# Layer 0: row maxima of the adjacency computed block by block inside the attention phase instead of all in the projection phase

A Trainium2 kernel in raw Bass, reviewed for correctness before it was run.

## The reference

~~~python
import numpy as np
import jax
import jax.numpy as jnp
def _softmax(x, axis=-1):
    return jax.nn.softmax(x, axis=axis)
def _gelu(x):
    return jax.nn.gelu(x, approximate=True)
def _silu(x):
    return jax.nn.silu(x)
def _sigmoid(x):
    return jax.nn.sigmoid(x)
def _layernorm(x, axis=-1, eps=1e-5):
    m = jnp.mean(x, axis=axis, keepdims=True)
    v = jnp.var(x, axis=axis, keepdims=True)
    return (x - m) / jnp.sqrt(v + eps)
def _scatter_add(tgt, idx, src, axis=0):
    return tgt.at[idx].add(src)
def _segment_sum(src, seg, n):
    return jax.ops.segment_sum(src, seg, n)
kernel_name = 'mk_adj_preln_d2_adj_512_b33270'
def setup_inputs(seed: int = 0):
    np.random.seed(seed)
    _w = jnp.asarray
    def _rec_inputs():
        import jax
        import jax.numpy as jnp
        _gk = jax.random.key(seed)
        x = -0.0005207 + 1.001 * jax.random.normal(jax.random.fold_in(_gk, 1), (4096, 512), jnp.float32)
        _a = jax.random.bernoulli(jax.random.fold_in(_gk, 2), 0.00195312, (4096, 4096))
        _a = jnp.logical_or(_a, jnp.swapaxes(_a, -1, -2))
        _a = jnp.logical_or(_a, jnp.eye(4096, dtype=bool))
        _af = _a.astype(jnp.float32)
        _af = _af * jax.random.uniform(jax.random.fold_in(_gk, 3), (4096, 4096), jnp.float32, 0.05, 1e+09)
        adj = _af
        return x, adj
    x, adj = _rec_inputs()
    def _L0_gnn_setup():
        import jax, jax.numpy as jnp
        import numpy as np
        N, IN_DIM, H, D = (4096, 512, 8, 64)
        NEG = -1000000000.0
        key = jax.random.key(seed)
        k1, k2, k3, k4, k5, k6 = jax.random.split(key, 6)
        data = jax.random.normal(k1, (N, IN_DIM), dtype=jnp.float32)
        r = jax.random.uniform(k2, (N, N), dtype=jnp.float32)
        connectivity = jnp.where(r < 0.05, 0.0, NEG).astype(jnp.float32)
        lim_w = float(np.sqrt(6.0 / (IN_DIM + H * D)))
        W = jax.random.uniform(k3, (H * D, IN_DIM), jnp.float32, -lim_w, lim_w)
        b = jnp.zeros((H * D,), jnp.float32)
        lim_p = float(np.sqrt(6.0 / (H * D + 1)))
        src_proj = jax.random.uniform(k4, (1, H, D), jnp.float32, -lim_p, lim_p)
        trg_proj = jax.random.uniform(k5, (1, H, D), jnp.float32, -lim_p, lim_p)
        return {'data': data, 'connectivity': connectivity, 'W': W, 'b': b, 'src_proj': src_proj, 'trg_proj': trg_proj}
    _L0_gnn_all = _L0_gnn_setup()
    _L0_gnn_in = {k: v for k, v in _L0_gnn_all.items() if k in ('W', 'b', 'src_proj', 'trg_proj', )}
    del _L0_gnn_all
    def _L1_gnn_setup():
        import jax, jax.numpy as jnp
        import numpy as np
        N = 4096
        INPUT_DIM = 512
        KEY_DIM = 64
        OUT_DIM = 512
        N_HEADS = 8
        def _xavier_normal(key, shape, gain):
            fan_in, fan_out = (shape[-2], shape[-1])
            std = gain * (2.0 / (fan_in + fan_out)) ** 0.5
            return jax.random.normal(key, shape, dtype=jnp.float32) * std
        key = jax.random.key(seed)
        kx, ka, kk, kq, kv, ko = jax.random.split(key, 6)
        gain = 2.0 ** 0.5
        node_matrix = jax.random.normal(kx, (N, INPUT_DIM), dtype=jnp.float32)
        adjacency_matrix = jax.random.randint(ka, (N, N), 0, 2).astype(jnp.float32)
        Wks = _xavier_normal(kk, (N_HEADS, INPUT_DIM, KEY_DIM), gain)
        Wqs = _xavier_normal(kq, (N_HEADS, INPUT_DIM, KEY_DIM), gain)
        Wvs = _xavier_normal(kv, (N_HEADS, INPUT_DIM, KEY_DIM), gain)
        Wo = _xavier_normal(ko, (N_HEADS, KEY_DIM, OUT_DIM), gain)
        return {'node_matrix': node_matrix, 'adjacency_matrix': adjacency_matrix, 'Wks': Wks, 'Wqs': Wqs, 'Wvs': Wvs, 'Wo': Wo}
    _L1_gnn_all = _L1_gnn_setup()
    _L1_gnn_in = {k: v for k, v in _L1_gnn_all.items() if k in ('Wks', 'Wqs', 'Wvs', 'Wo', )}
    del _L1_gnn_all
    return {
        "x": x,
        "adj": adj,
        "L0_gnn_W": _L0_gnn_in["W"],
        "L0_gnn_b": _L0_gnn_in["b"],
        "L0_gnn_src_proj": _L0_gnn_in["src_proj"],
        "L0_gnn_trg_proj": _L0_gnn_in["trg_proj"],
        "L1_gnn_Wks": _L1_gnn_in["Wks"],
        "L1_gnn_Wqs": _L1_gnn_in["Wqs"],
        "L1_gnn_Wvs": _L1_gnn_in["Wvs"],
        "L1_gnn_Wo": _L1_gnn_in["Wo"],
    }
def reference(x, adj, L0_gnn_W, L0_gnn_b, L0_gnn_src_proj, L0_gnn_trg_proj, L1_gnn_Wks, L1_gnn_Wqs, L1_gnn_Wvs, L1_gnn_Wo):
    import jax
    import jax.numpy as jnp
    def _L0_gnn_ref(data, connectivity, W, b, src_proj, trg_proj):
        import jax, jax.numpy as jnp
        import numpy as np
        N, IN_DIM, H, D = (4096, 512, 8, 64)
        NEG = -1000000000.0
        data1 = (data @ W.T + b).reshape(N, H, D)
        src = jnp.einsum('nhd,xhd->nh', data1, src_proj)
        trg = jnp.einsum('nhd,xhd->nh', data1, trg_proj)
        e = src.T[:, :, None] + trg.T[:, None, :]
        e = jnp.where(e >= 0, e, 0.01 * e)
        e = e + connectivity[None, :, :]
        scores = jax.nn.softmax(e, axis=-1)
        out = jnp.einsum('hnm,hmd->hnd', scores, data1.transpose(1, 0, 2))
        out = out.transpose(1, 0, 2).reshape(N, H * D)
        return out
    def _L1_gnn_ref(node_matrix, adjacency_matrix, Wks, Wqs, Wvs, Wo):
        import jax, jax.numpy as jnp
        import numpy as np
        N = 4096
        INPUT_DIM = 512
        KEY_DIM = 64
        OUT_DIM = 512
        N_HEADS = 8
        def _xavier_normal(key, shape, gain):
            fan_in, fan_out = (shape[-2], shape[-1])
            std = gain * (2.0 / (fan_in + fan_out)) ** 0.5
            return jax.random.normal(key, shape, dtype=jnp.float32) * std
        n = adjacency_matrix.shape[0]
        adj = jnp.maximum(adjacency_matrix, jnp.eye(n, dtype=adjacency_matrix.dtype))
        keys = jnp.einsum('nj,hjk->hnk', node_matrix, Wks)
        queries = jnp.einsum('nj,hjk->hnk', node_matrix, Wqs)
        values = jnp.einsum('nj,hjk->hnk', node_matrix, Wvs)
        key_dim = Wks.shape[-1]
        atts = jnp.einsum('hqk,hmk->hqm', queries, keys) / key_dim ** 0.5
        atts = atts - 1e+16 * (1.0 - adj)[None, :, :]
        atts = jax.nn.softmax(atts, axis=-1)
        return jnp.einsum('hqm,hmk,hko->qo', atts, values, Wo)
    h = jnp.maximum(_layernorm(x, axis=-1), 0.0)
    x = x + _L0_gnn_ref(h, adj, L0_gnn_W, L0_gnn_b, L0_gnn_src_proj, L0_gnn_trg_proj)
    h = jnp.maximum(_layernorm(x, axis=-1), 0.0)
    x = x + _L1_gnn_ref(h, adj, L1_gnn_Wks, L1_gnn_Wqs, L1_gnn_Wvs, L1_gnn_Wo)
    return x
_drawn_inputs = setup_inputs
def setup_inputs(seed=0):
    import zlib
    import numpy as np
    out = dict(_drawn_inputs(seed))
    spreads = {'L0_gnn_b': (0.0, 0.1)}
    factors = {}
    for name, (base, spread) in spreads.items():
        noise = np.random.default_rng([zlib.crc32(name.encode()), seed]).standard_normal(out[name].shape)
        drawn = base * np.exp(spread * noise) if base else spread * noise
        out[name] = jnp.asarray(drawn.astype(out[name].dtype))
    for name, factor in factors.items():
        out[name] = (out[name] * factor).astype(out[name].dtype)
    return out
~~~

## The kernel before

This version passed the check below.

Parts that the change does not touch are left out, as marked.

~~~python
import math
from contextlib import ExitStack
import concourse.bass as bass
from concourse import mybir
F32 = mybir.dt.float32
F16 = mybir.dt.float16
BF16 = mybir.dt.bfloat16
ALU = mybir.AluOpType
ACT = mybir.ActivationFunctionType
AX = mybir.AxisListType
P = 128
N = 4096
F = 512
H = 8
D = 64
HP = H // 2
NT = N // P
KC = F // P
QB = 512
NB = N // QB
SUB = QB // P
EPS = 1e-5
G_RING = 8
P_RING = 8
DEN = 32
QUAD = P // DEN
QK_SCALE = 256.0
W_SCALE = 256.0
H_SCALE = 16.0
TERMS = ((0, 0), (0, 1), (1, 0))
C_ROW = 4096.0
CREDIT = 2 * HP * NT
T_FLOOR = -70.0
VK = 2 * D + 2
VL = D + 2
def wait_apart(eng, sem, value, passed):
    eng.wait_ge(sem, value)
    eng.sem_inc(passed, 1)
def layer0_project(nc, T, DR):
    with ExitStack() as ctx:
        def sb(name, shape, dt=F32):
            return ctx.enter_context(nc.sbuf_tensor(name, shape, dt))
        def pb(name, shape, dt=F32):
            return ctx.enter_context(nc.psum_tensor(name, shape, dt))
        def sem(name):
            return ctx.enter_context(nc.semaphore("a_" + name))
        rows = [sb(f"a_rows{s}", [P, N]) for s in range(SUB)]
        xg = sb("a_xg", [P, SUB, F])
        h = sb("a_h", [P, SUB, F])
# ... lines 50 to 58 left out
        bp = sb("a_bp", [2 * H, 1])
        stats = sb("a_stats", [P, SUB, 6])
        mv = sb("a_mv", [P, SUB, 2])
        std = sb("a_std", [P, SUB])
        rstd = sb("a_rstd", [P, SUB])
        nmr = sb("a_nmr", [P, SUB])
        eps = sb("a_eps", [P, 1])
        st = sb("a_st", [2 * H, QB])
        r_sb = sb("a_r", [H, QB])
        am_row = sb("a_am_row", [NT, P])
        tc = sb("a_tc", [P, SUB, H])
        tz = sb("a_tz", [P, SUB, H])
        w = sb("a_w", [P, SUB, H])
        tp = [pb(f"a_tp{i}", [P, QB]) for i in range(2)]
        vp = [pb(f"a_vp{i}", [P, F]) for i in range(SUB)]
        stp = pb("a_stp", [2 * H, QB])
        small = pb("a_small", [P, 3, P])
        tq = small[:, 0, 0:SUB * 2 * H].rearrange("p (s k) -> p s k", s=SUB)
        setup, amp = small[:, 1, 0:KC * 2 * H], small[0:NT, 2, :]
        s_passed = sem("waits_passed")
        s_w = sem("w_in")
        s_row = [sem(f"row_in{s}") for s in range(SUB)]
        s_x = [sem(f"x_in{s}") for s in range(SUB)]
        s_rank = sem("row_ranked")
        s_wh = sem("weights_high")
        s_ws = sem("weights_split")
        s_hTh = sem("hT_high")
        s_tc = sem("t_clamped")
# ... lines 87 to 96 left out
        s_stp = sem("st_psum")
        s_st = sem("st")
        s_tq = sem("t_columns")
        s_wv = sem("wv")
        s_r = sem("r")
        s_rout = sem("r_stored")
        s_vp = sem("v_psum")
        s_v = sem("v_done")
        s_vw = sem("v_weighted")
        s_amp = sem("amax_transposed")
        s_am = sem("amax_row")
        s_amout = sem("amax_stored")
        block = ctx.enter_context(nc.Block())
        @block.sync
        def _(sp):
            sp.dma_start(T["identf"][:, :], DR["identf"]).then_inc(s_w, 16)
            sp.dma_start(T["identb"][:, :], DR["identb"]).then_inc(s_w, 16)
            sp.dma_start(wT[:, :, :], DR["W0T"].rearrange("(c p) n -> p c n", p=P)).then_inc(s_w, 16)
            sp.dma_start(wn[:, :, :], DR["W0"].rearrange("(c p) n -> p c n", p=P)).then_inc(s_w, 16)
            sp.dma_start(pj[:, :, :], DR["proj"].rearrange("(c p) n -> p c n", p=P)).then_inc(s_w, 16)
            sp.dma_start(bcol[:, :], DR["bcol"]).then_inc(s_w, 16)
            sp.dma_start(bias[:, :], DR["b"].partition_broadcast(P)).then_inc(s_w, 16)
            sp.sem_inc(s_rank, SUB)
            with sp.Fori(0, NB) as g:
                for s in range(SUB):
                    sp.wait_ge(s_rank, g * SUB + (s + 1))
                    sp.dma_start(rows[s][:, :], DR["adj"][bass.ds(g * QB + s * P, P), :]).then_inc(s_row[s], 16)
            sp.wait_ge(s_am, 1)
            sp.dma_start(DR["amax"].rearrange("(t p) -> t p", p=P), am_row[:, :]).then_inc(s_amout, 16)
            sp.wait_ge(s_amout, 16)
        def load_x(pool, g):
            for s in range(SUB):
                wait_apart(pool, s_h, g * SUB + (s + 1), s_passed)
                pool.dma_start(xg[:, s, :], DR["x"][bass.ds(g * QB + s * P, P), :]).then_inc(s_x[s], 16)
        def in_blocks(eng, body):
            with eng.Fori(0, NB - 1) as g:
                body(g, False)
            body(NB - 1, True)
        @block.gpsimd
        def _(pool):
            pool.memset(eps[:, :], EPS).then_inc(s_eps, 1)
            pool.sem_inc(s_h, SUB)
            load_x(pool, 0)
            pool.memset(T["V"][:, :, :, D:D + 2], 0.0).then_inc(s_vw, 1)
            def weigh_v(g, s):
                pool.wait_ge(s_v, g * SUB + (s + 1 + SUB))
                rows = T["V"][:, bass.ds(g * SUB + s, 1), :, :].rearrange("p a h k -> p (a h) k")
                nc.gpsimd.tensor_tensor(rows[:, :, 0:D], rows[:, :, 0:D], w[:, s, :].unsqueeze(2).to_broadcast([P, H, D]),
                                        ALU.mult).then_inc(s_vw, 1)
            def body(g, last):
                if not last:
                    load_x(pool, g + 1)
                pool.wait_ge(s_wv, g * 4 + 8)
# ... lines 150 to 153 left out
        def _(dve):
            dve.wait_ge(s_set, 1)
            nc.vector.tensor_copy(wpj[:, :, :], setup.rearrange("p (c k) -> p c k", c=KC)).then_inc(s_setc, 1)
            dve.wait_ge(s_set, 2)
            nc.vector.tensor_copy(bp[:, :], setup[0:2 * H, 0:1]).then_inc(s_setc, 1)
            dve.wait_ge(s_wh, 1)
            nc.vector.scalar_tensor_tensor(out=wS[:, 1, :, :], in0=wT[:, :, :], scalar=W_SCALE, in1=wS[:, 0, :, :],
# ... lines 161 to 167 left out
            def aggregate(g):
                wait_apart(dve, s_chain, g * (SUB + 1) + SUB, s_passed)
                for s in range(SUB):
                    nc.vector.bn_aggr(mv[:, s, :], stats[:, s, :]).then_inc(s_mv, 1)
            def norm(g):
                dve.wait_ge(s_std, g + 1)
                nc.vector.reciprocal(rstd[:, :], std[:, :]).then_inc(s_chain, 1)
                dve.wait_ge(s_chain, g * (SUB + 1) + (SUB + 1))
                nc.vector.scalar_tensor_tensor(out=nmr[:, :], in0=mv[:, :, 0], scalar=-1.0, in1=rstd[:, :],
                                               op0=ALU.mult, op1=ALU.mult).then_inc(s_norm, 1)
            def rank(g, s):
                dve.wait_ge(s_row[s], g * 16 + 16)
                nc.vector.reduce_max(T["amax"][:, bass.ds(g * SUB + s, 1)], rows[s][:, :], AX.X).then_inc(s_rank, 1)
            def store_v(g, s):
                dve.wait_ge(s_vp, g * SUB + (s + 1))
                rows = T["V"][:, bass.ds(g * SUB + s, 1), :, :].rearrange("p a h k -> p (a h) k")
                nc.vector.scalar_tensor_tensor(out=rows[:, :, 0:D], in0=vp[s][:, :].rearrange("p (h k) -> p h k", h=H),
                                               scalar=1.0 / (W_SCALE * H_SCALE),
                                               in1=bias[:, :].rearrange("p (h k) -> p h k", h=H),
                                               op0=ALU.mult, op1=ALU.add).then_inc(s_v, 1)
            def clamp_t(g):
                dve.wait_ge(s_tq, g + 1)
# ... lines 190 to 197 left out
            norm(0)
            def body(g, last):
                for c in range(KC):
                    dve.wait_ge(s_hTh, g * KC + (c + 1))
                    nc.vector.scalar_tensor_tensor(out=hT[:, 1, c, :], in0=tp[c % 2][:, :], scalar=H_SCALE, in1=hT[:, 0, c, :],
                                                   op0=ALU.mult, op1=ALU.subtract).then_inc(s_hT, 1)
                rank(g, 0)
                if not last:
                    for s in range(SUB):
                        bn(g + 1, s)
# ... lines 208 to 210 left out
                clamp_t(g)
                rank(g, 1)
                if not last:
                    norm(g + 1)
                store_v(g, 2)
                store_v(g, 3)
                rank(g, 2)
                rank(g, 3)
            in_blocks(dve, body)
            dve.wait_ge(s_amp, 1)
            nc.vector.tensor_copy(am_row[:, :], amp).then_inc(s_am, 1)
        @block.scalar
        def _(act):
            act.wait_ge(s_w, 16 * 7)
            nc.scalar.activation(wS[:, 0, :, :], wT[:, :, :], ACT.Copy, scale=W_SCALE).then_inc(s_wh, 1)
            act.wait_ge(s_setc, 2)
            nc.scalar.activation(wpjS[:, 0, :, :], wpj[:, :, :], ACT.Copy, scale=W_SCALE).then_inc(s_wh, 1)
            act.wait_ge(s_eps, 1)
            act.sem_inc(s_rout, 16)
            act.sem_inc(s_wv, 4)
            def root(g):
                act.wait_ge(s_mv, g * SUB + SUB)
# ... lines 233 to 239 left out
            relu(0)
            def body(g, last):
                for c in range(KC):
                    act.wait_ge(s_tp, g * KC + (c + 1))
# ... lines 244 to 250 left out
                act.wait_ge(s_r, g + 1)
                act.dma_start(DR["r"][:, bass.ds(g * QB, QB)], r_sb[:, :]).then_inc(s_rout, 16)
                act.wait_ge(s_tc, g * 2 + 2)
                nc.scalar.activation(T["u"][:, bass.ds(g * SUB, SUB), :], tc[:, :, :], ACT.Exp, scale=-0.99).then_inc(s_wv, 1)
                act.wait_ge(s_vw, g * SUB + 1)
                nc.scalar.activation(w[:, :, :], tz[:, :, :], ACT.Exp, scale=0.99).then_inc(s_wv, 1)
# ... lines 257 to 266 left out
        def _(pe):
# ... lines 268 to 280 left out
            pe.wait_ge(s_ws, 2)
            def body(g, last):
                for c in range(KC):
                    if c == 0:
                        pe.wait_ge(s_h, g * SUB + 2 * SUB)
                    pe.wait_ge(s_hT, g * KC + (c + 1))
                    for s in range(SUB):
                        mm = nc.tensor.transpose(tp[c % 2][:, s * P:(s + 1) * P], h[:, s, c * P:(c + 1) * P],
                                                 T["identf"][:, :])
                    mm.then_inc(s_tp, 1)
                pe.wait_ge(s_hT, g * KC + KC + 2)
                for c in range(KC):
                    for i, j in TERMS:
                        mm = nc.tensor.matmul(stp[:, :], wpjS[:, i, c, :], hT[:, j, c, :],
                                              start=(c == 0 and i == j == 0), stop=(c == KC - 1 and i == 1))
                mm.then_inc(s_stp, 1)
                for s in range(SUB):
                    pe.wait_ge(s_v, g * SUB + (s + 1))
                    for c in range(KC):
                        for i, j in TERMS:
                            mm = nc.tensor.matmul(vp[s][:, :], hT[:, i, c, s * P:(s + 1) * P], wS[:, j, c, :],
                                                  start=(c == 0 and i == j == 0), stop=(c == KC - 1 and i == 1))
                    mm.then_inc(s_vp, 1)
                    if s == 1:
                        wait_apart(pe, s_st, g + 1, s_passed)
                        for u in range(SUB):
                            mm = nc.tensor.transpose(tq[:, u, :], st[:, u * P:(u + 1) * P], T["identf"][0:2 * H, 0:2 * H])
                        mm.then_inc(s_tq, 1)
            in_blocks(pe, body)
            pe.wait_ge(s_rank, SUB + NT)
            nc.tensor.transpose(amp, T["amax"][:, :], T["identf"][:, :]).then_inc(s_amp, 1)
def layer0_attention(nc, T, DR):
    PAIR = 2
    LOADS = NT // PAIR
    STAGES = 4
    A_RING = 2
    P_STEPS = 2
    LIFTED = 1
    HV = H - LIFTED
    SHIFT_AHEAD = 3
    BANKS = HP + 1
    COPY_STEP, STORE_LOAD = 1, 9
    TURN_STEPS = (3, 5, 7, 9, 11)
    FIN_LAG = 2
    with ExitStack() as ctx:
        def sb(name, shape, dt=F32):
            return ctx.enter_context(nc.sbuf_tensor(name, shape, dt))
        def pb(name, shape, dt=F32):
            return ctx.enter_context(nc.psum_tensor(name, shape, dt))
        def sem(name):
            return ctx.enter_context(nc.semaphore("b_" + name))
        R = sb("b_R", [P, 2, H, QB])
        am = sb("b_am", [P, 2, QB])
        stage = sb("b_stage", [P, STAGES, PAIR, QB])
        PT = sb("b_P", [P, P_STEPS, H, QB])
        AS = sb("b_AS", [P, P_STEPS, QB])
        G = sb("b_G", [P, P_STEPS, LIFTED, QB])
        nu = sb("b_nu", [P, NT, LIFTED])
        oT = sb("b_oT", [P, BANKS, QB])
        rden = sb("b_rden", [P, SUB, HP, 2])
        o = sb("b_o", [P, 2, SUB, P])
        xg = sb("b_xg", [P, SUB, F])
        acc = [pb(f"b_acc{i}", [P, QB]) for i in range(HP)]
        den = pb("b_den", [P, QB])
        A = [pb(f"b_A{i}", [P, QB]) for i in range(A_RING)]
        turned = pb("b_turned", [P, QB])
        banks = [*acc, den]
        s_passed = sem("waits_passed")
        s_zero = sem("den_zeroed")
        s_am = [sem(f"amax_in{i}") for i in range(2)]
        s_R = [sem(f"r_in{i}") for i in range(2)]
        s_stage = [sem(f"adj_in{i}") for i in range(STAGES)]
        s_sub = sem("adj_shifted")
        s_exp = sem("adj_exp")
        s_expS = sem("adj_exp_sbuf")
# ... lines 356 to 358 left out
        s_P = sem("p_by_vector")
        s_Pp = sem("p_by_gpsimd")
        s_used = sem("p_used")
        s_copy = sem("acc_copied")
        s_turn = sem("acc_transposed")
        s_rd = sem("den_inverted")
        s_o = sem("o_scaled")
        s_fin = sem("x1_part_done")
        s_x = sem("x_in")
        s_out = sem("x1_stored")
        block = ctx.enter_context(nc.Block())
        def each_block(eng, body):
            body(0, 0, 0, True, False)
            with eng.Fori(0, NB // 2 - 1) as i:
                body(i * 2 + 1, i, 1, False, False)
                body(i * 2 + 2, i + 1, 0, False, False)
            body(NB - 1, NB // 2 - 1, 1, False, True)
        @block.sync
        def _(sp):
            def load_r(nb, par):
                sp.dma_start(am[:, par, :], DR["amax"][bass.ds(nb * QB, QB)].partition_broadcast(P)).then_inc(s_am[par], 16)
                for h in range(H):
                    sp.dma_start(R[:, par, h, :], DR["r"][h, bass.ds(nb * QB, QB)].partition_broadcast(P)).then_inc(s_R[par], 16)
            def load_a(nb, k):
                src = DR["adjT"][k * PAIR * P:(k + 1) * PAIR * P, bass.ds(nb * QB, QB)]
                sp.dma_start(stage[:, k % STAGES, :, :], src.rearrange("(m p) n -> p m n", p=P)).then_inc(s_stage[k % STAGES], 16)
            def store(nb):
                wait_apart(sp, s_fin, nb * HP + 2 * HP, s_passed)
                sp.dma_start(DR["x1"][bass.ds(nb * QB, QB), :].rearrange("(s p) f -> p s f", p=P), xg[:, :, :]).then_inc(s_out, 16)
                wait_apart(sp, s_out, nb * 16 + 16, s_passed)
            load_r(0, 0)
            def body(nb, half, par, first, last):
                for k in range(LOADS):
                    if not (first and k < STAGES):
                        wait_apart(sp, s_exp, nb * NT + (PAIR * (k - STAGES) + PAIR), s_passed)
                        wait_apart(sp, s_expS, nb * NT + (PAIR * (k - STAGES) + PAIR), s_passed)
                    load_a(nb, k)
                    if k == STAGES and not last:
                        if not first:
                            wait_apart(sp, s_sub, nb * NT, s_passed)
                            wait_apart(sp, s_P, nb * (NT * HV), s_passed)
                            wait_apart(sp, s_gap, nb * (NT * LIFTED), s_passed)
                        load_r(nb + 1, 1 - par)
                    if k == STORE_LOAD:
                        if not first:
                            store(nb - 1)
                        sp.dma_start(xg[:, :, :], DR["x"][bass.ds(nb * QB, QB), :].rearrange("(s p) f -> p s f", p=P)).then_inc(s_x, 16)
            each_block(sp, body)
            store(NB - 1)
        @block.gpsimd
        def _(pool):
            pool.sem_inc(s_fin, HP)
            def shift_adj(nb, half, par, m):
                if m == 0:
                    pool.wait_ge(s_am[par], half * 16 + 16)
                if m % PAIR == 0:
                    k = m // PAIR
                    pool.wait_ge(s_stage[k % STAGES], nb * (16 * LOADS // STAGES) + 16 * (k // STAGES + 1))
                tile = stage[:, m // PAIR % STAGES, m % PAIR, :]
                nc.gpsimd.tensor_tensor(tile, tile, am[:, par, :], ALU.subtract).then_inc(s_sub, 1)
            def add_o(nb, hp):
                if hp == 0:
# ... lines 421 to 424 left out
            def mask_lifted(nb, m, first):
# ... lines 426 to 428 left out
                for i in range(LIFTED):
                    pool.wait_ge(s_G, nb * (NT * LIFTED) + (m * LIFTED + i + 1))
                    nc.gpsimd.tensor_tensor(PT[:, m % P_STEPS, HV + i, :], G[:, m % P_STEPS, i, :], AS[:, m % P_STEPS, :],
                                            ALU.mult).then_inc(s_Pp, 1)
            def body(nb, half, par, first, last):
                for m in range(NT):
                    if m == 0:
# ... lines 436 to 446 left out
        def _(act):
            act.wait_ge(s_nu, 1)
            def exp_adj(nb, m, first):
                act.wait_ge(s_sub, nb * NT + (m + 1))
                if not (first and m < A_RING):
                    act.wait_ge(s_P, nb * (NT * HV) + (m - A_RING + 1) * HV)
# ... lines 453 to 467 left out
            def copy_acc(nb, b):
# ... lines 469 to 471 left out
                nc.scalar.activation(oT[:, b, :], banks[b][:, :], ACT.Copy).then_inc(s_copy, 1)
            def body(nb, half, par, first, last):
                for m in range(NT):
                    exp_adj(nb, m, first)
# ... lines 476 to 483 left out
        def _(dve):
            nc.vector.memset(den[:, :], 0.0).then_inc(s_zero, 1)
            dve.sem_inc(s_o, 1)
            nc.vector.tensor_scalar(nu[:, :, :], T["u"][:, :, HV:H], -1.0, None, ALU.mult).then_inc(s_nu, 1)
            def finish(nb, b):
                dve.wait_ge(s_turn, nb * BANKS + (b + 1 + BANKS))
                if b == 0:
                    view = turned[:, :].rearrange("p (s i j) -> p s i j", s=SUB, i=HP)
                    nc.vector.reciprocal(rden[:, :, :, :], view[:, :, :, 0:2]).then_inc(s_rd, 1)
                    return
                hp = b - 1
                dve.wait_ge(s_fin, nb * HP + (hp + 3))
                dve.wait_ge(s_rd, nb + 1)
                nc.vector.tensor_tensor(o[:, hp % 2, :, :].rearrange("p s (x d) -> p s x d", x=2),
                                        turned[:, :].rearrange("p (s x d) -> p s x d", s=SUB, x=2),
                                        rden[:, :, hp, :].unsqueeze(3).to_broadcast([P, SUB, 2, D]), ALU.mult).then_inc(s_o, 1)
            def body(nb, half, par, first, last):
                for m in range(NT):
                    if m == 0:
                        dve.wait_ge(s_R[par], half * (16 * H) + 16 * H)
                    dve.wait_ge(s_exp, nb * NT + (m + 1))
                    if not (first and m < P_STEPS):
                        dve.wait_ge(s_used, nb * NT + (m - P_STEPS + 1))
                    for h in range(HV):
                        nc.vector.scalar_tensor_tensor(out=PT[:, m % P_STEPS, h, :], in0=R[:, par, h, :],
                                                       scalar=T["u"][:, m, h:h + 1], in1=A[m % A_RING][:, :],
                                                       op0=ALU.max, op1=ALU.mult).then_inc(s_P, 1)
                    if not first and m - FIN_LAG in TURN_STEPS:
                        finish(nb - 1, TURN_STEPS.index(m - FIN_LAG))
            each_block(dve, body)
            for b in range(BANKS):
                finish(NB - 1, b)
        @block.tensor
        def _(pe):
            pe.wait_ge(s_zero, 1)
            pe.sem_inc(s_turn, BANKS)
            def turn(nb, b):
                pe.wait_ge(s_copy, nb * BANKS + BANKS)
# ... lines 522 to 525 left out
                for s in range(SUB):
                    mm = nc.tensor.transpose(turned[:, s * P:(s + 1) * P], oT[:, (b - 1) % BANKS, s * P:(s + 1) * P], T["identf"][:, :])
                mm.then_inc(s_turn, 1)
            def body(nb, half, par, first, last):
                for m in range(NT):
                    for h in range(H):
# ... lines 532 to 554 left out
def layer1_project(nc, T, DR):
    RING = 4
    UNSCALE = QK_SCALE / (W_SCALE * H_SCALE)
    PAIRS = 2 * HP
    with ExitStack() as ctx:
        def sb(name, shape, dt=F32):
            return ctx.enter_context(nc.sbuf_tensor(name, shape, dt))
        def pb(name, shape, dt=F32):
            return ctx.enter_context(nc.psum_tensor(name, shape, dt))
        def sem(name):
            return ctx.enter_context(nc.semaphore("c_" + name))
# ... lines 566 to 568 left out
        W = [sb(f"c_w{x}", [P, KC, F]) for x in "qkv"]
        WS = [sb(f"c_w{x}S", [P, 2, KC, F], F16) for x in "qkv"]
# ... lines 571 to 581 left out
        vp = [pb(f"c_vp{i}", [P, F]) for i in range(2)]
        s_passed = sem("waits_passed")
        s_w = sem("w_in")
        s_x = [sem(f"x_in{s}") for s in range(SUB)]
# ... lines 586 to 607 left out
        def _(sp):
# ... lines 609 to 613 left out
            with sp.Fori(0, NB) as g:
                for j in range(PAIRS):
                    sp.wait_ge(s_lo, g * PAIRS + (j + 1))
                    row, i, to = (j % HP) * P, j % RING, "qk"[j // HP]
                    for half, tile in (("h", hi), ("l", lo)):
                        sp.dma_start(DR[to + half][row:row + P, bass.ds(g * QB, QB)], tile[:, i, :]).then_inc(s_qout[i], 16)
                for s in range(SUB):
                    sp.wait_ge(s_v, g * SUB + (s + 3))
# ... lines 622 to 625 left out
            sp.wait_ge(s_vout, 16 * SUB * (NB + 1))
        def in_blocks(eng, body):
            with eng.Fori(0, NB - 1) as g:
                body(g, False)
            body(NB - 1, True)
        @block.gpsimd
        def _(pool):
# ... lines 633 to 637 left out
            with pool.Fori(0, NB) as g:
                for s in range(SUB):
                    wait_apart(pool, s_h, g * SUB + (s + 1), s_passed)
                    pool.dma_start(xg[:, s, :], DR["x1"][bass.ds(g * QB + s * P, P), :]).then_inc(s_x[s], 16)
        @block.vector
        def _(dve):
# ... lines 644 to 646 left out
            def aggregate(g):
                wait_apart(dve, s_chain, g * (SUB + 1) + SUB, s_passed)
                for s in range(SUB):
                    nc.vector.bn_aggr(mv[:, s, :], stats[:, s, :]).then_inc(s_mv, 1)
# ... lines 651 to 660 left out
            for i in range(3):
                dve.wait_ge(s_wh, i + 1)
                nc.vector.scalar_tensor_tensor(out=WS[i][:, 1, :, :], in0=W[i][:, :, :], scalar=W_SCALE, in1=WS[i][:, 0, :, :],
                                               op0=ALU.mult, op1=ALU.subtract).then_inc(s_ws, 1)
            def body(g, last):
                for c in range(KC):
                    dve.wait_ge(s_hTh, g * KC + (c + 1))
# ... lines 668 to 686 left out
        def _(act):
# ... lines 688 to 701 left out
            for s in range(SUB):
                relu(0, s)
            def body(g, last):
                for c in range(KC):
                    act.wait_ge(s_tp, g * KC + (c + 1))
# ... lines 707 to 722 left out
        def _(pe):
            pe.wait_ge(s_ws, 3)
            pe.sem_inc(s_hT, KC)
            pe.sem_inc(s_v, 2)
            def body(g, last):
                pe.wait_ge(s_h, g * SUB + 2 * SUB)
                for c in range(KC):
# ... lines 730 to 753 left out
def layer1_attention(nc, T, DR):
    TILES = 2 * HP * NT
    PAIR = 2 * NT
    STEPS = HP * NT
    LAG = 2
    F_RING, H_RING = 4, 8
    H_STEPS = H_RING // 2
    GROUPS = 4
    PER = NT // GROUPS
    MC = N // QB
    GUARDS = 2 * SUB * MC
    CW = 1024
    CH = N // CW
    CHUNKS = SUB * CH
    M1_USES = HP + SUB
    ROW_OPS = CH + 2
    MASK_OPS = 1 + SUB * ROW_OPS
    FIRST_G, LAST_G = 5, 29
    MT_STEP = 10
    K = D + 1
    COPY_STEP, NORM_STEP, TURN_STEP, BACK_STEP, WO_STEP, STORE_STEP = LAG, 3, 5, 7, 11, 28
    EXP_SCALE = 1.0 / (QK_SCALE * QK_SCALE * D ** 0.5)
    P_SHIFT = math.log(4096.0) / EXP_SCALE
    MASK_FLOOR = -32768.0 / EXP_SCALE
# ... lines 778 to 792 left out
    AHEAD = NT - MT_STEP
# ... lines 794 to 815 left out
    FIRST_C, LAST_C = (HP - 2) * NT + 20, (HP - 1) * NT + 5
    CHUNK_STEPS = [*range(FIRST_C, FIRST_C + CHUNKS - CH), *range(LAST_C, LAST_C + CH)]
    POOL_SLOTS = (0, 1, 2, 3)
    PER_RING = (F_RING - len(POOL_SLOTS), len(POOL_SLOTS))
    SPLITS = tuple(n * TILES // F_RING for n in PER_RING)
# ... lines 821 to 824 left out
    with ExitStack() as ctx:
        def sb(name, shape, dt=F32):
            return ctx.enter_context(nc.sbuf_tensor(name, shape, dt))
        def pb(name, shape, dt=F32):
            return ctx.enter_context(nc.psum_tensor(name, shape, dt))
        def sem(name):
            return ctx.enter_context(nc.semaphore("d_" + name))
        KA = sb("d_KA", [P, 2, 2, N], F16)
        KB = sb("d_KB", [P, 2, N], F16)
        V = sb("d_V", [P, NT, 2, VK], F16)
        QA = sb("d_QA", [P, 2, 2, QB], F16)
        QL = sb("d_QL", [P, 2, 2, QB], F16)
        MR = sb("d_MR", [P, SUB, N], BF16)
        MT = sb("d_MT", [P, NT, QB], BF16)
# ... lines 839 to 841 left out
        PF = sb("d_PF", [P, F_RING, QB])
        PH = sb("d_PH", [P, H_RING, QB], F16)
        PL = sb("d_PL", [P, H_RING, QB], F16)
# ... lines 845 to 861 left out
        misc0h = misc0[:, :].bitcast(BF16)
        s_passed = sem("waits_passed")
        s_const = sem("const_in")
        s_set = sem("constants_set")
# ... lines 866 to 898 left out
        def load_q(sp, par, hp, nb):
            for x in range(2):
                row = (2 * hp + x) * D
                for half in range(2):
                    sp.dma_start(QA[half * D:(half + 1) * D, par, x, :], DR["qh"][row:row + D, bass.ds(nb * QB, QB)]).then_inc(s_Q[par], 16)
                sp.dma_start(QL[0:D, par, x, :], DR["ql"][row:row + D, bass.ds(nb * QB, QB)]).then_inc(s_Q[par], 16)
        def load_kb(sp, hp, i):
            cols = slice(i * PER * P, (i + 1) * PER * P)
# ... lines 907 to 909 left out
        def load_v(sp, hp, i):
            rows = slice(i * PER * P, (i + 1) * PER * P)
            sp.dma_start(V[:, i * PER:(i + 1) * PER, :, :].rearrange("p m a n -> p m (a n)"),
                         DR["v1"][hp, rows, :].rearrange("(m p) k -> p m k", p=P)).then_inc(s_V[i], 16)
        def load_diagonals(sp, nb):
            for s in range(SUB):
                rows = bass.ds(nb * QB + s * P, P)
                sp.dma_start(dblk[:, s, :], DR["adj"][rows, bass.ds(nb * QB + s * P, P)]).then_inc(s_dblk, 16)
        def load_chunk(sp, nb, ci):
            s, c = divmod(ci, CH)
            sp.dma_start(stage[:, ci % 2, :], DR["adj"][bass.ds(nb * QB + s * P, P), c * CW:(c + 1) * CW]).then_inc(s_stage[ci % 2], 16)
        def chunk_done(ci):
            return 1 + ROW_OPS * (ci // CH) + ci % CH + 1
        @block.sync
        def _(sp):
# ... lines 925 to 931 left out
            for ci in range(2, CHUNKS):
                sp.wait_ge(s_mk, chunk_done(ci - 2))
                load_chunk(sp, 0, ci)
            for i in range(GROUPS):
                load_kb(sp, 0, i)
                load_v(sp, 0, i)
            def store(nb):
                wait_apart(sp, s_m1, nb * M1_USES + (M1_USES + 1), s_passed)
                sp.dma_start(DR["out"][bass.ds(nb * QB, QB), :].rearrange("(s p) f -> p s f", p=P), xr[:, :, :]).then_inc(s_out, 16)
                wait_apart(sp, s_out, nb * 16 + 16, s_passed)
            def body(nb, first):
                for hp in range(HP):
                    nxt, par = (hp + 1) % HP, (hp + 1) % 2
                    for mb in range(NT):
                        step = hp * NT + mb
                        if mb == 0:
                            wait_apart(sp, s_S, nb * TILES + (hp * PAIR + CREDIT), s_passed)
                            load_q(sp, par, nxt, nb if hp < HP - 1 else (nb + 1) % NB)
                            load_ka(sp, par, nxt)
# ... lines 951 to 958 left out
                        if step == FIRST_C - 3:
                            wait_apart(sp, s_mk, nb * MASK_OPS + MASK_OPS, s_passed)
                            load_diagonals(sp, (nb + 1) % NB)
                            chunks = range(2)
                        else:
                            chunks = [CHUNK_STEPS.index(step) + 2] if step in CHUNK_STEPS[:CHUNKS - 2] else []
                        for ci in chunks:
                            done = chunk_done(ci - 2) if ci >= 2 else chunk_done(CHUNKS + ci - 2) - MASK_OPS
                            wait_apart(sp, s_mk, nb * MASK_OPS + (MASK_OPS + done), s_passed)
                            load_chunk(sp, (nb + 1) % NB, ci)
                        if step == STORE_STEP:
                            if not first:
                                store(nb - 1)
                            sp.dma_start(xr[:, :, :], DR["x1"][bass.ds(nb * QB, QB), :].rearrange("(s p) f -> p s f", p=P)).then_inc(s_x, 16)
            body(0, True)
            with sp.Fori(0, NB - 1) as i:
# ... lines 975 to 980 left out
            for i in range(GROUPS):
                sp.wait_ge(s_KB[i], 32 * (HP * NB + 1))
                sp.wait_ge(s_V[i], 16 * (HP * NB + (1 if i < GROUPS - 1 else 0)))
        def split(eng, engine, nb, t):
            engine.wait_ge(s_P, nb * TILES + (CREDIT + t + 1))
            eng.tensor_tensor(PL[:, t % H_RING, :], PF[:, t % F_RING, :], PH[:, t % H_RING, :],
# ... lines 987 to 1041 left out
        def _(dve):
# ... lines 1043 to 1053 left out
            def mask_setup(nb):
                nc.vector.tensor_scalar(brow[:, :], T["amax"][:, bass.ds(nb * SUB, SUB)], 1.0, None,
                                        ALU.max).then_inc(s_mk, 1)
            def mask_chunk(run, nb, ci):
                s, c = divmod(ci, CH)
                at = run * MASK_OPS + chunk_done(ci)
                dve.wait_ge(s_stage[ci % 2], run * (16 * CHUNKS // 2) + 16 * (ci // 2 + 1))
                dve.wait_ge(s_mk, at - 1)
                nc.vector.tensor_scalar(MR[:, s, c * CW:(c + 1) * CW], stage[:, ci % 2, :], brow[:, s:s + 1], MASK_FLOOR,
# ... lines 1063 to 1065 left out
                dve.wait_ge(s_dblk, run * (16 * SUB) + 16 * SUB)
                nc.vector.tensor_tensor(dblk[:, s, :], dblk[:, s, :], T["identf"][:, :], ALU.max).then_inc(s_mk, 1)
                dve.wait_ge(s_mk, at + 1)
                nc.vector.tensor_scalar(MR[:, s, bass.ds(nb * QB + s * P, P)], dblk[:, s, :], brow[:, s:s + 1], MASK_FLOOR,
                                        ALU.is_lt, ALU.mult).then_inc(s_mk, 1)
            def guard(it, gi, mask_count=None):
# ... lines 1072 to 1074 left out
                if gi >= 2 or not isinstance(it, int):
                    dve.wait_ge(s_gm, it * GUARDS + (gi - 1))
                wait_apart(dve, s_G, it * GUARDS + (gi + 1), s_passed)
                nc.vector.tensor_tensor_reduce(out=junk[:, gi % 2, :], in0=gd[gi % 2][:, :], in1=MR[:, s, c * QB:(c + 1) * QB],
                                               scale=1.0, scalar=-3.0e38, op0=ALU.add, op1=ALU.max,
                                               accum_out=gm[:, s, c:c + 1]).then_inc(s_gm, 1)
                if c == MC - 1 and s == SUB - 1:
                    dve.wait_ge(s_gm, it * GUARDS + (gi + 1))
                    nc.vector.reduce_max(cm[:, :], gm[:, :, :], AX.X).then_inc(s_cm, 1)
                    dve.wait_ge(s_cm, it * 2 + (x + 1))
                    if not (isinstance(it, int) and it == 0 and x == 0):
# ... lines 1086 to 1159 left out
        def _(pe):
# ... lines 1161 to 1165 left out
            def guard(it, par, gi, count):
# ... lines 1167 to 1173 left out
                nc.tensor.matmul(gd[gi % 2][:, :], QA[:, par, x, s * P:(s + 1) * P], KA[:, par, x, c * QB:(c + 1) * QB],
                                 start=True, stop=True).then_inc(s_G, 1)
            def crow(it, x, uses):
                pe.wait_ge(s_cmh, it * 2 + (x + 1))
# ... lines 1178 to 1188 left out
            def scores(nb, hp, mb, x):
# ... lines 1190 to 1193 left out
                nc.tensor.matmul(bank, KB[:, x, mb * P:(mb + 1) * P], QL[:, par, x, :], start=False, stop=False)
                nc.tensor.matmul(bank, T["identb"][:, :], MT[:, mb, :], start=False, stop=True).then_inc(s_S, 1)
            def products(nb, step):
                hp, mb = divmod(step, NT)
# ... lines 1198 to 1298 left out
def build(nc, DR):
    with ExitStack() as ctx:
        def sb(name, shape, dt=F32):
            return ctx.enter_context(nc.sbuf_tensor(name, shape, dt))
        T = {
# ... lines 1304 to 1306 left out
        with ExitStack() as layer0:
            def sb0(name, shape, dt=F32):
                return layer0.enter_context(nc.sbuf_tensor(name, shape, dt))
# ... lines 1310 to 1315 left out
_SCRATCH = [("amax", (N,), F32), ("r", (H, N), F32), ("x1", (N, F), F32), ("v1", (HP, N, 2 * VK), F16),
            ("qh", (F, N), F16), ("ql", (F, N), F16), ("kh", (F, N), F16), ("kl", (F, N), F16)]
def kernel(**inputs):
# ... lines 1319 to 1336 left out
    DR = {k[3:]: nc.dram_tensor(k, v.shape, mybir.dt.from_np(v.dtype), kind="ExternalInput").ap() for k, v in arrays.items()}
    DR |= {k: nc.dram_tensor(f"scratch_{k}", shape, dt, kind="Internal").ap() for k, shape, dt in _SCRATCH}
    DR["out"] = nc.dram_tensor("out_dram", (N, F), F32, kind="ExternalOutput").ap()
# ... lines 1340 to 1342 left out
~~~

## The change

The projection phase now ranks only the first 512 adjacency rows and stores their maxima. While attention works on block `nb`, the sync queue streams block `nb + 1`'s adjacency rows as sixteen 1024-column chunks through a four-slot ring. The vector engine reduces one chunk per step from step 4, folds the partial maxima into `T["amax"]`, and the sync queue stores them and broadcasts them back before the next block starts. This takes most of the 64 MiB adjacency read and its reductions out of the projection phase, and it drops the PSUM transpose of the maxima.

~~~diff
--- before.py
+++ after.py
@@ -64,18 +64,17 @@
         nmr = sb("a_nmr", [P, SUB])
         eps = sb("a_eps", [P, 1])
         st = sb("a_st", [2 * H, QB])
         r_sb = sb("a_r", [H, QB])
-        am_row = sb("a_am_row", [NT, P])
         tc = sb("a_tc", [P, SUB, H])
         tz = sb("a_tz", [P, SUB, H])
         w = sb("a_w", [P, SUB, H])
         tp = [pb(f"a_tp{i}", [P, QB]) for i in range(2)]
         vp = [pb(f"a_vp{i}", [P, F]) for i in range(SUB)]
         stp = pb("a_stp", [2 * H, QB])
-        small = pb("a_small", [P, 3, P])
+        small = pb("a_small", [P, 2, P])
         tq = small[:, 0, 0:SUB * 2 * H].rearrange("p (s k) -> p s k", s=SUB)
-        setup, amp = small[:, 1, 0:KC * 2 * H], small[0:NT, 2, :]
+        setup = small[:, 1, 0:KC * 2 * H]
         s_passed = sem("waits_passed")
         s_w = sem("w_in")
         s_row = [sem(f"row_in{s}") for s in range(SUB)]
         s_x = [sem(f"x_in{s}") for s in range(SUB)]
@@ -102,10 +101,8 @@
         s_rout = sem("r_stored")
         s_vp = sem("v_psum")
         s_v = sem("v_done")
         s_vw = sem("v_weighted")
-        s_amp = sem("amax_transposed")
-        s_am = sem("amax_row")
         s_amout = sem("amax_stored")
         block = ctx.enter_context(nc.Block())
         @block.sync
         def _(sp):
@@ -115,23 +112,22 @@
             sp.dma_start(wn[:, :, :], DR["W0"].rearrange("(c p) n -> p c n", p=P)).then_inc(s_w, 16)
             sp.dma_start(pj[:, :, :], DR["proj"].rearrange("(c p) n -> p c n", p=P)).then_inc(s_w, 16)
             sp.dma_start(bcol[:, :], DR["bcol"]).then_inc(s_w, 16)
             sp.dma_start(bias[:, :], DR["b"].partition_broadcast(P)).then_inc(s_w, 16)
-            sp.sem_inc(s_rank, SUB)
-            with sp.Fori(0, NB) as g:
-                for s in range(SUB):
-                    sp.wait_ge(s_rank, g * SUB + (s + 1))
-                    sp.dma_start(rows[s][:, :], DR["adj"][bass.ds(g * QB + s * P, P), :]).then_inc(s_row[s], 16)
-            sp.wait_ge(s_am, 1)
-            sp.dma_start(DR["amax"].rearrange("(t p) -> t p", p=P), am_row[:, :]).then_inc(s_amout, 16)
+            for s in range(SUB):
+                sp.dma_start(rows[s][:, :], DR["adj"][s * P:(s + 1) * P, :]).then_inc(s_row[s], 16)
+            sp.wait_ge(s_rank, SUB)
+            sp.dma_start(DR["amax"][0:QB].rearrange("(t p) -> p t", p=P), T["amax"][:, 0:SUB],
+                         allow_slow_non_contiguous=True).then_inc(s_amout, 16)
             sp.wait_ge(s_amout, 16)
         def load_x(pool, g):
             for s in range(SUB):
                 wait_apart(pool, s_h, g * SUB + (s + 1), s_passed)
                 pool.dma_start(xg[:, s, :], DR["x"][bass.ds(g * QB + s * P, P), :]).then_inc(s_x[s], 16)
         def in_blocks(eng, body):
-            with eng.Fori(0, NB - 1) as g:
-                body(g, False)
+            body(0, False)
+            with eng.Fori(0, NB - 2) as i:
+                body(i + 1, False)
             body(NB - 1, True)
         @block.gpsimd
         def _(pool):
             pool.memset(eps[:, :], EPS).then_inc(s_eps, 1)
@@ -175,10 +171,11 @@
                 dve.wait_ge(s_chain, g * (SUB + 1) + (SUB + 1))
                 nc.vector.scalar_tensor_tensor(out=nmr[:, :], in0=mv[:, :, 0], scalar=-1.0, in1=rstd[:, :],
                                                op0=ALU.mult, op1=ALU.mult).then_inc(s_norm, 1)
             def rank(g, s):
-                dve.wait_ge(s_row[s], g * 16 + 16)
-                nc.vector.reduce_max(T["amax"][:, bass.ds(g * SUB + s, 1)], rows[s][:, :], AX.X).then_inc(s_rank, 1)
+                if isinstance(g, int) and g == 0:
+                    dve.wait_ge(s_row[s], 16)
+                    nc.vector.reduce_max(T["amax"][:, s:s + 1], rows[s][:, :], AX.X).then_inc(s_rank, 1)
             def store_v(g, s):
                 dve.wait_ge(s_vp, g * SUB + (s + 1))
                 rows = T["V"][:, bass.ds(g * SUB + s, 1), :, :].rearrange("p a h k -> p (a h) k")
                 nc.vector.scalar_tensor_tensor(out=rows[:, :, 0:D], in0=vp[s][:, :].rearrange("p (h k) -> p h k", h=H),
@@ -216,10 +213,8 @@
                 store_v(g, 3)
                 rank(g, 2)
                 rank(g, 3)
             in_blocks(dve, body)
-            dve.wait_ge(s_amp, 1)
-            nc.vector.tensor_copy(am_row[:, :], amp).then_inc(s_am, 1)
         @block.scalar
         def _(act):
             act.wait_ge(s_w, 16 * 7)
             nc.scalar.activation(wS[:, 0, :, :], wT[:, :, :], ACT.Copy, scale=W_SCALE).then_inc(s_wh, 1)
@@ -306,10 +301,8 @@
                         for u in range(SUB):
                             mm = nc.tensor.transpose(tq[:, u, :], st[:, u * P:(u + 1) * P], T["identf"][0:2 * H, 0:2 * H])
                         mm.then_inc(s_tq, 1)
             in_blocks(pe, body)
-            pe.wait_ge(s_rank, SUB + NT)
-            nc.tensor.transpose(amp, T["amax"][:, :], T["identf"][:, :]).then_inc(s_amp, 1)
 def layer0_attention(nc, T, DR):
     PAIR = 2
     LOADS = NT // PAIR
     STAGES = 4
@@ -319,8 +312,12 @@
     HV = H - LIFTED
     SHIFT_AHEAD = 3
     BANKS = HP + 1
     COPY_STEP, STORE_LOAD = 1, 9
+    CW = N // 4
+    CHUNKS = SUB * N // CW
+    ROW_RING = 4
+    FIRST_RANK, AMAX_LOAD = 4, 13
     TURN_STEPS = (3, 5, 7, 9, 11)
     FIN_LAG = 2
     with ExitStack() as ctx:
         def sb(name, shape, dt=F32):
@@ -339,8 +336,10 @@
         oT = sb("b_oT", [P, BANKS, QB])
         rden = sb("b_rden", [P, SUB, HP, 2])
         o = sb("b_o", [P, 2, SUB, P])
         xg = sb("b_xg", [P, SUB, F])
+        rows = sb("b_rows", [P, ROW_RING, CW])
+        part = sb("b_part", [P, SUB, N // CW])
         acc = [pb(f"b_acc{i}", [P, QB]) for i in range(HP)]
         den = pb("b_den", [P, QB])
         A = [pb(f"b_A{i}", [P, QB]) for i in range(A_RING)]
         turned = pb("b_turned", [P, QB])
@@ -364,8 +363,12 @@
         s_rd = sem("den_inverted")
         s_o = sem("o_scaled")
         s_fin = sem("x1_part_done")
         s_x = sem("x_in")
+        s_row = [sem(f"row_in{i}") for i in range(ROW_RING)]
+        s_rank = sem("chunk_ranked")
+        s_amax = sem("rows_ranked")
+        s_amout = sem("amax_stored")
         s_out = sem("x1_stored")
         block = ctx.enter_context(nc.Block())
         def each_block(eng, body):
             body(0, 0, 0, True, False)
@@ -374,10 +377,21 @@
                 body(i * 2 + 2, i + 1, 0, False, False)
             body(NB - 1, NB // 2 - 1, 1, False, True)
         @block.sync
         def _(sp):
+            def load_am(nb, par):
+                sp.dma_start(am[:, par, :], DR["amax"][bass.ds(nb * QB, QB)].partition_broadcast(P)).then_inc(s_am[par], 16)
+            def load_rows(nb, ci):
+                s, c = divmod(ci, N // CW)
+                src = DR["adj"][bass.ds(nb * QB + s * P, P), c * CW:(c + 1) * CW]
+                sp.dma_start(rows[:, ci % ROW_RING, :], src).then_inc(s_row[ci % ROW_RING], 16)
+            def store_amax(nb):
+                wait_apart(sp, s_amax, nb + 1, s_passed)
+                sp.dma_start(DR["amax"][bass.ds(nb * QB + QB, QB)].rearrange("(t p) -> p t", p=P),
+                             T["amax"][:, bass.ds(nb * SUB + SUB, SUB)],
+                             allow_slow_non_contiguous=True).then_inc(s_amout, 16)
+                wait_apart(sp, s_amout, nb * 16 + 16, s_passed)
             def load_r(nb, par):
-                sp.dma_start(am[:, par, :], DR["amax"][bass.ds(nb * QB, QB)].partition_broadcast(P)).then_inc(s_am[par], 16)
                 for h in range(H):
                     sp.dma_start(R[:, par, h, :], DR["r"][h, bass.ds(nb * QB, QB)].partition_broadcast(P)).then_inc(s_R[par], 16)
             def load_a(nb, k):
                 src = DR["adjT"][k * PAIR * P:(k + 1) * PAIR * P, bass.ds(nb * QB, QB)]
@@ -385,8 +399,9 @@
             def store(nb):
                 wait_apart(sp, s_fin, nb * HP + 2 * HP, s_passed)
                 sp.dma_start(DR["x1"][bass.ds(nb * QB, QB), :].rearrange("(s p) f -> p s f", p=P), xg[:, :, :]).then_inc(s_out, 16)
                 wait_apart(sp, s_out, nb * 16 + 16, s_passed)
+            load_am(0, 0)
             load_r(0, 0)
             def body(nb, half, par, first, last):
                 for k in range(LOADS):
                     if not (first and k < STAGES):
@@ -394,12 +409,21 @@
                         wait_apart(sp, s_expS, nb * NT + (PAIR * (k - STAGES) + PAIR), s_passed)
                     load_a(nb, k)
                     if k == STAGES and not last:
                         if not first:
-                            wait_apart(sp, s_sub, nb * NT, s_passed)
                             wait_apart(sp, s_P, nb * (NT * HV), s_passed)
                             wait_apart(sp, s_gap, nb * (NT * LIFTED), s_passed)
                         load_r(nb + 1, 1 - par)
+                    for ci in range(2 * k, 2 * k + 2):
+                        if not last and ci < CHUNKS:
+                            if not (first and ci < ROW_RING):
+                                wait_apart(sp, s_rank, nb * CHUNKS + (ci - ROW_RING + 1), s_passed)
+                            load_rows(nb + 1, ci)
+                    if k == AMAX_LOAD and not last:
+                        store_amax(nb)
+                        if not first:
+                            wait_apart(sp, s_sub, nb * NT, s_passed)
+                        load_am(nb + 1, 1 - par)
                     if k == STORE_LOAD:
                         if not first:
                             store(nb - 1)
                         sp.dma_start(xg[:, :, :], DR["x"][bass.ds(nb * QB, QB), :].rearrange("(s p) f -> p s f", p=P)).then_inc(s_x, 16)
@@ -496,8 +520,15 @@
                 dve.wait_ge(s_rd, nb + 1)
                 nc.vector.tensor_tensor(o[:, hp % 2, :, :].rearrange("p s (x d) -> p s x d", x=2),
                                         turned[:, :].rearrange("p (s x d) -> p s x d", s=SUB, x=2),
                                         rden[:, :, hp, :].unsqueeze(3).to_broadcast([P, SUB, 2, D]), ALU.mult).then_inc(s_o, 1)
+            def rank_chunk(nb, ci):
+                s, c = divmod(ci, N // CW)
+                dve.wait_ge(s_row[ci % ROW_RING], nb * (16 * CHUNKS // ROW_RING) + 16 * (ci // ROW_RING + 1))
+                nc.vector.reduce_max(part[:, s, c:c + 1], rows[:, ci % ROW_RING, :], AX.X).then_inc(s_rank, 1)
+                if ci == CHUNKS - 1:
+                    dve.wait_ge(s_rank, nb * CHUNKS + CHUNKS)
+                    nc.vector.reduce_max(T["amax"][:, bass.ds(nb * SUB + SUB, SUB)], part[:, :, :], AX.X).then_inc(s_amax, 1)
             def body(nb, half, par, first, last):
                 for m in range(NT):
                     if m == 0:
                         dve.wait_ge(s_R[par], half * (16 * H) + 16 * H)
@@ -507,8 +538,10 @@
                     for h in range(HV):
                         nc.vector.scalar_tensor_tensor(out=PT[:, m % P_STEPS, h, :], in0=R[:, par, h, :],
                                                        scalar=T["u"][:, m, h:h + 1], in1=A[m % A_RING][:, :],
                                                        op0=ALU.max, op1=ALU.mult).then_inc(s_P, 1)
+                    if not last and FIRST_RANK <= m < FIRST_RANK + CHUNKS:
+                        rank_chunk(nb, m - FIRST_RANK)
                     if not first and m - FIN_LAG in TURN_STEPS:
                         finish(nb - 1, TURN_STEPS.index(m - FIN_LAG))
             each_block(dve, body)
             for b in range(BANKS):
~~~

## The check

The check is the build for the chip, then a run in the instruction-level simulator with its race detector on. The run must end, and the outputs must be finite and agree with the reference within bounds. The ways it can end:

A. it passes
B. a data race: two accesses to the same memory (SBUF, PSUM or DRAM) that nothing orders, a PSUM bank conflict among them
C. a semaphore race: a wait that different increments can meet, or an increment or clear that is not ordered with a wait and can change what the wait sees
D. deadlock or hang: instructions wait on each other for ever, whether the build finds the cycle, the simulator stops, or the run times out
E. NaN or inf turns up in an output or on the way
F. wrong values: finite, but they differ from the reference by more than the check allows
G. a read of memory that was never written or still holds another tile's data, or an access out of bounds
H. the build refuses the kernel: no space, an operand or instruction that the hardware rules do not allow, or a check of the builder such as low-precision accumulation
I. the chip stops the program with an error

## The review, before the run

**Projection phase.** `in_blocks` now runs block 0, then 1 to 6, then 7 on every engine that uses it, so block counts are unchanged. `rank` fires only for the integer 0, which gives four increments of `s_rank`. The initial credit is gone, so `sp.wait_ge(s_rank, SUB)` means four finished reductions. The store is awaited through `s_amout`. Removing `amp` leaves `small` within one bank. Safe.

**Space.** Attention tensors were about 114 KiB per partition, and `rows` adds 16 KiB. With `T["V"]` at about 66 KiB if fp32, plus small tensors, the total is near 198 KiB. The Trainium skill's SBUF page gives about 208 KiB usable. Fits.

**`rows` and `s_row`.** Each slot gets four DMAs per block, 64 counts, matching `nb * (16 * CHUNKS // ROW_RING) + 16 * (ci // ROW_RING + 1)`. A slot is reloaded only after `s_rank` reaches `nb * 16 + ci - 3`, which is chunk `ci - 4` reduced. For `ci < 4` this reaches correctly into the previous block. No race.

**`part`.** The final reduction waits for all sixteen ranks. The next block's writes follow it through `s_amax`, the sync queue and `s_row`. Safe.

**`T["amax"]`, DRAM `amax`, `am`.** Columns 4 to 31 are written for `nb` 0 to 6, so layer 1 finds all 32. The store waits for `s_amax`, the reload waits for `s_amout`, and the overwrite of `am[1-par]` waits for `s_sub >= nb * NT`. The `s_am` counts match `half * 16 + 16`. Moving the `s_sub` wait away from `load_r` is fine, because it guarded only `am`.

**Numerics.** A maximum of maxima is exact.

**Build.** The four-byte scattered store relies on `allow_slow_non_contiguous=True`, and the DMA source in SBUF has a register offset. Both are plausible but not shown elsewhere. A small risk.

**Progress of the sync queue.** This deserves the least trust. In iteration `k` the queue issues `load_a(nb, k)`, holding tiles 2k and 2k+1. It then waits for room for chunks 2k and 2k+1. Chunk 2k+1 needs chunk 2k-3 reduced, and that happens on the vector engine after step m = 2k+1. `load_a(k+1)` therefore cannot be issued until vector step 2k+1 is over. The four-stage adjacency prefetch no longer runs ahead for k = 2 to 7.

The first block at k = 2 gives concrete numbers:

- Chunk 5 waits for `s_rank >= 2`, which is chunk 1, reduced at m = 5.
- Vector step 5 waits for `s_used >= 4`, so the tensor engine must have finished step 3.
- Step 3 has the lifted head, whose `PT` comes from gpsimd's `mask_lifted(3)`.
- Gpsimd is in order and shifts `SHIFT_AHEAD = 3` tiles ahead. If each step does `shift_adj(m + 3)` before `mask_lifted(m)`, then `shift_adj(6)` stands in front of `mask_lifted(3)`.
- `shift_adj(6)` waits on `s_stage[3]` for load 3, and load 3 sits behind the sync queue's wait for chunk 5.

That closes a cycle: sync → vector → tensor → gpsimd → sync. No credit breaks it, since `first and ci < ROW_RING` exempts only chunks 0 to 3. Before the change the sync queue at k waited, in this first block, only for exp of tiles up to 2k-7, so shifting ahead was harmless.

The gpsimd loop body is partly left out. Were `mask_lifted(m)` issued before `shift_adj(m + 3)`, only tile 5, in load 2, would be needed and the kernel would just squeeze through. The visible `if m == 0:` opening suggests a shift prologue, then the next shift, then the mask, and the projection phase likewise prefetches before it consumes. That makes the cycle the likelier reading.

**Later waits.** At k = 13 `s_amax` needs vector step 19. That needs `mask_lifted(17)` and at most tile 20, in load 10, already issued. Fine.

Chances: A 27, B 3, C 1, D 58, E 1, F 2, G 1, H 6, I 1.

Forecast: D

## The result

The version deadlocked.

~~~text
DeadlockException: Deadlock detected!
simulate(): machine quiescent with 52 timeline(s) still parked — deadlock:
  core 0 I-1993: parked on SemWait { wait: SyncWait { sync_type: semaphore, id: 144, ant_name: Some("b_adj_in3"), wait_mode: sem_ge_imm, wait_value: Some(16), wait_reg: None }, receive_overhead_ns: 35 }
  core 0 I-1996: parked on DeviceAcquire { device: Engine { engine: Pool, component: WAIT_STAGE }, role: OTHER, parts: DeviceParts { mask: 65535, mode: 0 } }
  core 0 I-2965: parked on SemWait { wait: SyncWait { sync_type: semaphore, id: 152, ant_name: Some("b_p_by_gpsimd"), wait_mode: sem_ge_imm, wait_value: Some(4), wait_reg: None }, receive_overhead_ns: 8 }
  core 0 I-2966: parked on DeviceAcquire { device: Engine { engine: Activation, component: WAIT_STAGE }, role: OTHER, parts: DeviceParts { mask: 65535, mode: 0 } }
  core 0 I-2968: parked on DeviceAcquire { device: Engine { engine: Activation, component: WAIT_STAGE }, role: OTHER, parts: DeviceParts { mask: 65535, mode: 0 } }
  core 0 I-2970: parked on DeviceAcquire { device: Engine { engine: Activation, component: WAIT_STAGE }, role: OTHER, parts: DeviceParts { mask: 65535, mode: 0 } }
  core 0 I-4328: parked on SemWait { wait: SyncWait { sync_type: semaphore, id: 153, ant_name: Some("b_p_used"), wait_mode: sem_ge_imm, wait_value: Some(4), wait_reg: None }, receive_overhead_ns: 7 }
  core 0 I-4329: parked on DeviceAcquire { device: Engine { engine: DVE, component: WAIT_STAGE }, role: OTHER, parts: DeviceParts { mask: 65535, mode: 0 } }
  core 0 I-4330: parked on DeviceAcquire { device: Engine { engine: DVE, component: WAIT_STAGE }, role: OTHER, parts: DeviceParts { mask: 65535, mode: 0 } }
  core 0 I-4331: parked on DeviceAcquire { device: Engine { engine: DVE, component: WAIT_STAGE }, role: OTHER, parts: DeviceParts { mask: 65535, mode: 0 } }
  core 0 I-4332: parked on DeviceAcquire { device: Engine { engine: DVE, component: WAIT_STAGE }, role: OTHER, parts: DeviceParts { mask: 65535, mode: 0 } }
  core 0 I-4333: parked on DeviceAcquire { device: Engine { engine: DVE, component: WAIT_STAGE }, role: OTHER, parts: DeviceParts { mask: 65535, mode: 0 } }
  core 0 I-4334: parked on DeviceAcquire { device: Engine { engine: DVE, component: WAIT_STAGE }, role: OTHER, parts: DeviceParts { mask: 65535, mode: 0 } }
  core 0 I-4336: parked on DeviceAcquire { device: Engine { engine: DVE, component: WAIT_STAGE }, role: OTHER, parts: DeviceParts { mask: 65535, mode: 0 } }
[cut]
~~~

## The repair

A later version passed the same check. Against the failing version:

~~~diff
--- before.py
+++ after.py
@@ -310,19 +310,19 @@
     P_STEPS = 2
     LIFTED = 1
     HV = H - LIFTED
     SHIFT_AHEAD = 3
     BANKS = HP + 1
     COPY_STEP, STORE_LOAD = 1, 9
     CW = N // 4
     CHUNKS = SUB * N // CW
     ROW_RING = 4
-    FIRST_RANK, AMAX_LOAD = 4, 13
+    FIRST_RANK, FIRST_LOAD, AMAX_LOAD = 4, 10, 14
     TURN_STEPS = (3, 5, 7, 9, 11)
     FIN_LAG = 2
     with ExitStack() as ctx:
         def sb(name, shape, dt=F32):
             return ctx.enter_context(nc.sbuf_tensor(name, shape, dt))
         def pb(name, shape, dt=F32):
             return ctx.enter_context(nc.psum_tensor(name, shape, dt))
         def sem(name):
             return ctx.enter_context(nc.semaphore("b_" + name))
@@ -407,20 +407,20 @@
                     if not (first and k < STAGES):
                         wait_apart(sp, s_exp, nb * NT + (PAIR * (k - STAGES) + PAIR), s_passed)
                         wait_apart(sp, s_expS, nb * NT + (PAIR * (k - STAGES) + PAIR), s_passed)
                     load_a(nb, k)
                     if k == STAGES and not last:
                         if not first:
                             wait_apart(sp, s_P, nb * (NT * HV), s_passed)
                             wait_apart(sp, s_gap, nb * (NT * LIFTED), s_passed)
                         load_r(nb + 1, 1 - par)
-                    for ci in range(2 * k, 2 * k + 2):
-                        if not last and ci < CHUNKS:
+                    for ci in range(2 * k - FIRST_LOAD, 2 * k - FIRST_LOAD + 2):
+                        if not last and 0 <= ci < CHUNKS:
                             if not (first and ci < ROW_RING):
                                 wait_apart(sp, s_rank, nb * CHUNKS + (ci - ROW_RING + 1), s_passed)
                             load_rows(nb + 1, ci)
                     if k == AMAX_LOAD and not last:
                         store_amax(nb)
                         if not first:
                             wait_apart(sp, s_sub, nb * NT, s_passed)
                         load_am(nb + 1, 1 - par)
                     if k == STORE_LOAD:
~~~

## Which parts matter

Each of these was run through the same check:

- only the part of the repair at lines 319 to 319 (from `FIRST_RANK, AMAX_LOAD = 4, 13`) of the failing version: deadlocked, as before

## Why

The fault is where the row loads sit in the sync queue. In the failing version, iteration `k` issues `load_a(nb, k)` and then runs `for ci in range(2 * k, 2 * k + 2):`, waiting on `s_rank` for ring space. `load_a` of `k + 1` comes after that wait in the same queue.

Take block 0, where `nb` is 0, and place each wait in code order.

- **Sync queue, k = 2.** Load 2 is issued first. Chunk 4 needs `s_rank >= 1` and chunk 5 needs `s_rank >= 2`. Load 3 comes later.
- **Vector engine.** `FIRST_RANK` is 4, so chunk 1 is reduced at the end of step 5. Before its first `scalar_tensor_tensor`, step 5 has `dve.wait_ge(s_used, nb * NT + (m - P_STEPS + 1))`, which is 0 + 5 - 2 + 1 = 4. The dump shows exactly `b_p_used` at 4, with vector instructions queued behind it.
- **Tensor engine.** A fourth use means step 3 is finished. Its lifted head in `PT` is the fourth increment of `s_Pp`, from `mask_lifted` at m = 3.
- **Gpsimd.** The dump shows a wait on `b_adj_in3` for 16. In `shift_adj` that is load 3, first requested at m = 6. The dump also shows `b_p_by_gpsimd` short of 4, so the mask of step 3 had not completed while the queue stood at tile 6. The shift of tile 6 therefore precedes that mask, as `SHIFT_AHEAD = 3` suggests.

So the sync queue waits for vector step 5, step 5 waits for tensor step 3, and step 3 waits for gpsimd's mask. The mask is behind a wait for load 3, which is behind the sync queue's own wait. In general, chunk 2k+1 needs chunk 2k-3, reduced at vector step 2k+1. That needs mask 2k-1, behind the shift of tile 2k+2, which is load k+1. Chunks 0 to 3 are exempt in the first block, so k = 2 is the first trip to close the cycle.

The cure is `for ci in range(2 * k - FIRST_LOAD, 2 * k - FIRST_LOAD + 2):` with `FIRST_LOAD` at 10. Chunk 5 still waits for chunk 1, but at k = 7, when load 3 has long been issued. In general the last chunk at k now needs vector step 2k-9 and so at most tile 2k-8, which is load k-4.

The new delay does not starve the vector engine. Chunk 0 is issued at k = 5, whose `load_a` needs the exponentials of tiles 0 to 3 only, and vector step 4 needs more than that anyway. This removes the cycle rather than hiding it. `0 <= ci` is required because `ci` is negative before k = 5.

Line 319 alone still deadlocked. It leaves `FIRST_LOAD` unused, so that run shows moving `AMAX_LOAD` from 13 to 14 does not cure the fault. By the arithmetic that move is unnecessary: `store_amax` needs vector step 19, hence tile 20, which load 10 carries. Keeping 13 with the new range was not run.

The printed dump does not show the sync queue's or the tensor engine's own waits, so those two links come from the counts and the ring structure. Nor does it name the engine that waits on `b_p_by_gpsimd`. The scalar-engine entries after it have the next numbers, which points to the scalar queue.

## On a chip

The same cycle would hang a chip, since every link is a semaphore wait in an in-order instruction queue and nothing outside the cycle raises the counts. The Trainium skill's page on debugging hangs lists an unsatisfiable set of semaphore waits as a cause, and the run would end as an execution timeout; no run on a chip is shown.

## The review in hindsight

The review forecast D and named the cycle the dump shows. The deciding step was to count, in the sync queue's own order, what stands behind the new wait: "`load_a(k+1)` therefore cannot be issued until vector step 2k+1 is over". It then put numbers on k = 2. Two of them, `s_used >= 4` at vector step 5 and load 3 on `s_stage[3]`, appear unchanged in the tool text.

The one open link was gpsimd's order of shift and mask, in a body partly left out. The review stated both orders and what each would lead to, and kept 27 for a pass. The dump closes that link in the direction it preferred.

It left the scalar engine out of the trace. The entry on `b_p_by_gpsimd` at 4, probably from that queue, is a side branch that waits on the same mask and is not needed for the cycle.

## What to carry to other kernels

When a new stream of loads joins an existing in-order queue, write down for each new wait which later instructions of that queue it holds back, and follow the awaited increment through every engine to see whether it needs one of them. Count run-ahead explicitly: here a shift three tiles ahead turned a wait for step 2k+1 into a need for load k+1. Issuing the new loads five iterations later in the queue, while the ring and its reader stay the same, is what breaks the cycle by the counts above; the version that passed also moved `AMAX_LOAD` by one.
